# Regrouping the adapter and FFN phases into pairs of units over four shared PSUM tensors, with a new gather and scatter schedule

A Trainium2 kernel in raw Bass, reviewed for correctness before it was run.

## The reference

~~~python
import numpy as np
import jax
import jax.numpy as jnp
def _softmax(x, axis=-1):
    return jax.nn.softmax(x, axis=axis)
def _gelu(x):
    return jax.nn.gelu(x, approximate=True)
def _silu(x):
    return jax.nn.silu(x)
def _sigmoid(x):
    return jax.nn.sigmoid(x)
def _layernorm(x, axis=-1, eps=1e-05):
    m = jnp.mean(x, axis=axis, keepdims=True)
    v = jnp.var(x, axis=axis, keepdims=True)
    return (x - m) / jnp.sqrt(v + eps)
def _scatter_add(tgt, idx, src, axis=0):
    return tgt.at[idx].add(src)
def _segment_sum(src, seg, n):
    return jax.ops.segment_sum(src, seg, n)
kernel_name = 'mk_adaln_ffn_d1_seqx_r4_86e2f0'
def setup_inputs(seed: int=0):
    np.random.seed(seed)
    _w = jnp.asarray
    def _rec_inputs():
        import jax
        import jax.numpy as jnp
        _rk = jax.random.key(seed)
        x = -7.109e-05 + 0.9999 * jax.random.normal(jax.random.fold_in(_rk, 1), (8, 256, 1024), jnp.float32)
        _lenS = 256 - jax.random.randint(jax.random.fold_in(_rk, 7), (8,), 0, max(1, 256 // 4) + 1, jnp.int32)
        _lenS2 = 256 - jax.random.randint(jax.random.fold_in(_rk, 8), (8,), 0, max(1, 256 // 4) + 1, jnp.int32)
        itok_B_0_15 = jax.random.randint(jax.random.fold_in(_rk, 11), (8,), 0, 16, jnp.int32)
        return (x, itok_B_0_15)
    x, itok_B_0_15 = _rec_inputs()
    def _L0_cond_setup():
        import jax, jax.numpy as jnp
        import numpy as np
        MAX_LORAS = 16
        IN, OUT = (1024, 1024)
        B, S = (8, 512)
        key = jax.random.key(seed)
        k1, k2, k3 = jax.random.split(key, 3)
        x = jax.random.normal(k1, (B, S, IN), dtype=jnp.float32)
        adapter_ids = jax.random.randint(k2, (B,), 0, MAX_LORAS)
        weight = jax.random.normal(k3, (MAX_LORAS, OUT, IN), dtype=jnp.float32) * 0.02
        return {'x': x, 'adapter_ids': adapter_ids, 'weight': weight}
    _L0_cond_all = _L0_cond_setup()
    _L0_cond_in = {k: v for k, v in _L0_cond_all.items() if k in ('weight',)}
    del _L0_cond_all
    def _L0_ffn_setup():
        import jax, jax.numpy as jnp
        import numpy as np
        B, L, H, Dh, M = (4, 512, 16, 64, 256)
        D = H * Dh
        key = jax.random.key(seed)
        kx, ku, kd, kp = jax.random.split(key, 4)
        x = jax.random.normal(kx, (B, L, D), dtype=jnp.float32)
        up = jax.random.normal(ku, (H, Dh, M), dtype=jnp.float32)
        down = jax.random.normal(kd, (H, M, Dh), dtype=jnp.float32)
        perm = jax.random.permutation(kp, D)
        return {'x': x, 'up': up, 'down': down, 'perm': perm}
    _L0_ffn_all = _L0_ffn_setup()
    _L0_ffn_in = {k: v for k, v in _L0_ffn_all.items() if k in ('up', 'down', 'perm')}
    del _L0_ffn_all
    return {'x': x, 'itok_B_0_15': itok_B_0_15, 'L0_cond_weight': _L0_cond_in['weight'], 'L0_ffn_up': _L0_ffn_in['up'], 'L0_ffn_down': _L0_ffn_in['down'], 'L0_ffn_perm': _L0_ffn_in['perm']}
def reference(x, itok_B_0_15, L0_cond_weight, L0_ffn_up, L0_ffn_down, L0_ffn_perm):
    import jax
    import jax.numpy as jnp
    def _L0_cond_ref(x, adapter_ids, weight):
        import jax, jax.numpy as jnp
        import numpy as np
        MAX_LORAS = 16
        IN, OUT = (1024, 1024)
        B, S = (8, 512)
        w = weight[adapter_ids]
        return jnp.einsum('bsi,boi->bso', x, w)
    def _L0_ffn_ref(x, up, down, perm):
        import jax, jax.numpy as jnp
        import numpy as np
        B, L, H, Dh, M = (4, 512, 16, 64, 256)
        D = H * Dh
        b, l, Dm = x.shape
        h, d = (up.shape[0], up.shape[1])
        unperm = jnp.argsort(perm)
        t = x.reshape(b * l, Dm)
        t = t[:, perm]
        t = t.reshape(b * l, h, d)
        t = jnp.einsum('bhd,hdm->bhm', t, up)
        t = jax.nn.gelu(t, approximate=False)
        t = jnp.einsum('bhm,hmd->bhd', t, down)
        t = t.reshape(b * l, h * d)
        t = t[:, unperm]
        out = t.reshape(b, l, Dm)
        return out
    x = x + _L0_ffn_ref(_L0_cond_ref(x, itok_B_0_15, L0_cond_weight), L0_ffn_up, L0_ffn_down, L0_ffn_perm)
    return x
_drawn_inputs = setup_inputs
def setup_inputs(seed=0):
    import zlib
    import numpy as np
    out = dict(_drawn_inputs(seed))
    spreads = {}
    factors = {}
    for name, (base, spread) in spreads.items():
        noise = np.random.default_rng([zlib.crc32(name.encode()), seed]).standard_normal(out[name].shape)
        drawn = base * np.exp(spread * noise) if base else spread * noise
        out[name] = jnp.asarray(drawn.astype(out[name].dtype))
    for name, factor in factors.items():
        out[name] = (out[name] * factor).astype(out[name].dtype)
    return out
~~~

## The kernel before

This version passed the check below.

~~~python
from contextlib import ExitStack
import numpy as np
import concourse.bass as bass
from concourse import mybir
F32 = mybir.dt.float32
F32R = mybir.dt.float32r
I32 = mybir.dt.int32
ALU = mybir.AluOpType
ACT = mybir.ActivationFunctionType
P = 128
B, S, D = 8, 256, 1024
NW = 16
H, DH, M = 16, 64, 256
KT = D // P
OU = 256
OT = OU // P
LPB = D // OU
BC = 2
CH = B // BC
TOK = BC * S
LU = BC * LPB
FU = H // 2
MT = M // P
HALF = KT // 2
NL = B * LPB
NF = CH * FU
FIRST = [(0, 1), (1, 3), (3, 5), (5, KT)]
PIECES = len(FIRST)
X_BY_ACT = 2
WARM = 4
WRAW, WS, XS = 4, 2, 2
YS, TG, SS, HS, XR = 4, 6, 2, 2, 10
SKEW = 11
STEPS = NF + SKEW
UP_STEPS = (7, 8)
UP_HEADS = FU // len(UP_STEPS)
UP_AFTER, DOWN_AFTER = 5, 6
ROWS_AHEAD, LAG = 3, 5
def build(nc, x_cols, x_rows, w, up, down, perm, ids, out_rows):
    y_rows = nc.dram_tensor("y_rows", [CH * D, TOK], F32, kind="Internal").ap()
    ctx = ExitStack()
    with ctx:
        def sb(name, shape, dt):
            return ctx.enter_context(nc.sbuf_tensor(name, shape, dt))
        def pb(name, shape):
            return ctx.enter_context(nc.psum_tensor(name, shape, F32))
        def sem(name):
            return ctx.enter_context(nc.semaphore(name))
        ones = sb("ones", [P, TOK], F32)
        idx = sb("idx", [P, CH, FU], I32)
        w_raw = sb("w_raw", [P, WRAW, KT, OU], F32)
        w_hi = sb("w_hi", [P, WS, KT, OU], F32R)
        w_lo = sb("w_lo", [P, WS, KT, OU], F32R)
        x_raw = sb("x_raw", [P, KT, S], F32)
        x_hi = sb("x_hi", [P, XS, KT, S], F32R)
        x_lo = sb("x_lo", [P, XS, KT, S], F32R)
        up_hi = sb("up_hi", [P, FU, M], F32R)
        up_lo = sb("up_lo", [P, FU, M], F32R)
        down_sb = sb("down_sb", [P, H, MT, DH], F32)
        y_out = sb("y_out", [P, YS, OT, S], F32)
        t_raw = sb("t_raw", [P, TG, TOK], F32)
        t_hi = sb("t_hi", [P, SS, TOK], F32R)
        t_lo = sb("t_lo", [P, SS, TOK], F32R)
        hidden = sb("hidden", [P, HS, MT, 2, TOK], F32)
        rows = sb("rows", [P, XR, TOK], F32)
        up_raw = hidden[:, 0, :, :, :].rearrange("p m h t -> p (m h t)").rearrange("p (f m) -> p f m", f=FU)
        ps_y = [pb(f"ps_y{i}", [P, OT, S]) for i in range(2)]
        ps_up = [pb(f"ps_up{m}", [P, 2, TOK]) for m in range(MT)]
        ps_dn = [pb(f"ps_dn{i}", [P, TOK]) for i in range(2)]
        perm_in = sem("perm_in")
        first_w_in = [sem(f"first_w_in{n}") for n in range(PIECES)]
        first_x_in = [sem(f"first_x_in{n}") for n in range(PIECES)]
        second_w_in = [sem(f"second_w_in{n}") for n in range(2)]
        w_in = [sem(f"w_in{i}") for i in range(WRAW)]
        x_in = sem("x_in")
        up_in = sem("up_in")
        down_in = sem("down_in")
        y_parked = [sem(f"y_parked{i}") for i in range(YS)]
        t_in = [sem(f"t_in{i}") for i in range(TG)]
        rows_in = [sem(f"rows_in{i}") for i in range(XR)]
        out_written = [sem(f"out_written{i}") for i in range(XR)]
        ones_set = sem("ones_set")
        first_w_hi = sem("first_w_hi")
        first_w_lo = sem("first_w_lo")
        first_x_hi = sem("first_x_hi")
        first_x_lo = sem("first_x_lo")
        idx_ready = sem("idx_ready")
        w_hi_done = sem("w_hi_done")
        w_lo_done = sem("w_lo_done")
        x_hi_done = sem("x_hi_done")
        x_lo_done = sem("x_lo_done")
        up_hi_done = sem("up_hi_done")
        up_lo_done = sem("up_lo_done")
        lora_done = sem("lora_done")
        y_copied = sem("y_copied")
        t_hi_done = sem("t_hi_done")
        t_lo_done = sem("t_lo_done")
        up_done = sem("up_done")
        gelu_done = sem("gelu_done")
        down_done = sem("down_done")
        added = sem("added")
        block = ctx.enter_context(nc.Block(no_gpsimd_drain=True))
        def lora_of(n):
            return n if n < NL else None
        def ffn_of(n):
            return n - SKEW if n >= SKEW else None
        def w_landed(g):
            return 16 * (g // WRAW + (g % WRAW > 1))
        @block.sync
        def _(sp):
            def adapter_of(b):
                return sp.value_load(ids[0:1, b:b + 1], min_val=0, max_val=NW - 1)
            def w_rows(adapter, i, k):
                return w[bass.ds(adapter * LPB + i, 1), :, k, :].rearrange("a p k o -> (a p) k o")
            def load_w(g, adapter):
                if g == WRAW:
                    sp.wait_ge(first_w_lo, PIECES)
                elif g > WRAW:
                    sp.wait_ge(w_lo_done, 2 * (g - WRAW))
                sp.dma_start(w_raw[:, g % WRAW, :, :], w_rows(adapter, g % LPB, slice(0, KT))).then_inc(w_in[g % WRAW], 16)
            def load_x(b):
                if b == 1:
                    sp.wait_ge(first_x_lo, PIECES)
                else:
                    sp.wait_ge(x_lo_done, b - 1)
                sp.dma_start(x_raw[:, :, :], x_cols[b, :, :, :]).then_inc(x_in, 16)
            adapter = adapter_of(0)
            for n in range(PIECES):
                k = slice(*FIRST[n])
                sp.dma_start(w_raw[:, 0, k, :], w_rows(adapter, 0, k)).then_inc(first_w_in[n], 16)
                if n + 1 >= X_BY_ACT and n + 1 < PIECES:
                    k = slice(*FIRST[n + 1])
                    sp.dma_start(x_raw[:, k, :], x_cols[0, :, k, :]).then_inc(first_x_in[n + 1], 16)
            for n in range(2):
                k = slice(n * HALF, (n + 1) * HALF)
                sp.dma_start(w_raw[:, 1, k, :], w_rows(adapter, 1, k)).then_inc(second_w_in[n], 16)
            for g in range(2, NL):
                if g % LPB == 0:
                    adapter = adapter_of(g // LPB)
                load_w(g, adapter)
                if g % LPB == 3 and g // LPB + 1 < B:
                    load_x(g // LPB + 1)
                if g == UP_AFTER:
                    sp.dma_start(up_raw[:, :, :], up).then_inc(up_in, 16)
                if g == DOWN_AFTER:
                    sp.dma_start(down_sb[:, :, :, :], down).then_inc(down_in, 16)
        @block.gpsimd
        def _(pool):
            pool.dma_start(idx[:, 0, :], perm).then_inc(perm_in, 16)
            pool.wait_ge(perm_in, 16)
            for chunk in range(1, CH):
                nc.gpsimd.tensor_scalar(idx[:, chunk, :], idx[:, 0, :], D * chunk, None, ALU.add).then_inc(idx_ready, 1)
            pool.wait_ge(idx_ready, CH - 1)
            def rows_of(f):
                return bass.IndirectOffsetOnAxis(ap=idx[:, f // FU, f % FU:f % FU + 1], axis=0)
            def gather_t(f):
                chunk = f // FU
                if f % FU == 0:
                    for s in range(YS):
                        pool.wait_ge(y_parked[s], 16 * (LU // YS) * (chunk + 1))
                if f >= TG:
                    pool.wait_ge(t_lo_done, f - TG + 1)
                nc.gpsimd.indirect_dma_start(t_raw[:, f % TG, :], None, y_rows[0:D * (chunk + 1), :],
                                             rows_of(f)).then_inc(t_in[f % TG], 16)
            def gather_rows(f):
                if f >= XR:
                    pool.wait_ge(out_written[f % XR], 16 * (f // XR))
                nc.gpsimd.indirect_dma_start(rows[:, f % XR, :], None, x_rows, rows_of(f)).then_inc(rows_in[f % XR], 16)
            def scatter(f):
                pool.wait_ge(added, f + 1)
                nc.gpsimd.indirect_dma_start(out_rows, rows_of(f), rows[:, f % XR, :], None).then_inc(out_written[f % XR], 16)
            pool.wait_ge(lora_done, LU - 2)
            for f in range(ROWS_AHEAD):
                gather_rows(f)
            for f in range(NF):
                gather_t(f)
                if f + ROWS_AHEAD < NF:
                    gather_rows(f + ROWS_AHEAD)
                if f >= LAG:
                    scatter(f - LAG)
            for f in range(NF - LAG, NF):
                scatter(f)
            for s in range(XR):
                pool.wait_ge(out_written[s], 16 * ((NF - 1 - s) // XR + 1))
        @block.scalar
        def _(act):
            def w_high(g):
                if g == 1:
                    act.wait_ge(second_w_in[0], 16)
                else:
                    act.wait_ge(w_in[g % WRAW], w_landed(g))
                if g >= WS:
                    act.wait_ge(lora_done, g - WS + 1)
                for n in range(2):
                    k = slice(n * HALF, (n + 1) * HALF)
                    if g == 1 and n == 1:
                        act.wait_ge(second_w_in[1], 16)
                    nc.scalar.activation(w_hi[:, g % WS, k, :], w_raw[:, g % WRAW, k, :], ACT.Copy).then_inc(w_hi_done, 1)
            def x_high(b):
                act.wait_ge(x_in, 16 * b)
                if b >= XS:
                    act.wait_ge(lora_done, LPB * (b - XS + 1))
                nc.scalar.activation(x_hi[:, b % XS, :, :], x_raw[:, :, :], ACT.Copy).then_inc(x_hi_done, 1)
            def up_high(n):
                f = slice(n * UP_HEADS, (n + 1) * UP_HEADS)
                act.wait_ge(up_in, 16)
                nc.scalar.activation(up_hi[:, f, :], up_raw[:, f, :], ACT.Copy).then_inc(up_hi_done, 1)
            def y_copy(g):
                act.wait_ge(lora_done, g + 1)
                if g >= YS:
                    act.wait_ge(y_parked[g % YS], 16 * (g // YS))
                if g == 0:
                    nc.scalar.activation(y_out[:, 0, 0, :], ps_y[0][:, 0, :], ACT.Copy)
                    nc.scalar.activation(y_out[:, 0, 1, :], ps_dn[0][:, 0:S], ACT.Copy).then_inc(y_copied, 1)
                else:
                    nc.scalar.activation(y_out[:, g % YS, :, :], ps_y[g % 2][:, :, :], ACT.Copy).then_inc(y_copied, 1)
            def y_park(g):
                row = (g // LU) * D + (g % LPB) * OU
                tok = (g // LPB % BC) * S
                act.wait_ge(y_copied, g + 1)
                act.dma_start(y_rows[row:row + OU, tok:tok + S].rearrange("(o p) s -> p o s", o=OT),
                              y_out[:, g % YS, :, :]).then_inc(y_parked[g % YS], 16)
            def t_high(f):
                act.wait_ge(t_in[f % TG], 16 * (f // TG + 1))
                if f >= SS:
                    act.wait_ge(up_done, MT * (f - SS + 1))
                nc.scalar.activation(t_hi[:, f % SS, :], t_raw[:, f % TG, :], ACT.Copy).then_inc(t_hi_done, 1)
            def gelu(f):
                if f == 0:
                    act.wait_ge(up_lo_done, len(UP_STEPS))
                if f >= HS:
                    act.wait_ge(down_done, f - HS + 1)
                for m in range(MT):
                    act.wait_ge(up_done, MT * f + m + 1)
                    nc.scalar.activation(hidden[:, f % HS, m, :, :], ps_up[m][:, :, :], ACT.Gelu).then_inc(gelu_done, 1)
            for n in range(X_BY_ACT):
                k = slice(*FIRST[n])
                act.dma_start(x_raw[:, k, :], x_cols[0, :, k, :]).then_inc(first_x_in[n], 16)
            def first_x_high(n):
                k = slice(*FIRST[n])
                act.wait_ge(first_x_in[n], 16)
                nc.scalar.activation(x_hi[:, 0, k, :], x_raw[:, k, :], ACT.Copy).then_inc(first_x_hi, 1)
            def first_w_high(n):
                k = slice(*FIRST[n])
                act.wait_ge(first_w_in[n], 16)
                nc.scalar.activation(w_hi[:, 0, k, :], w_raw[:, 0, k, :], ACT.Copy).then_inc(first_w_hi, 1)
            for n in range(X_BY_ACT):
                first_x_high(n)
            first_w_high(0)
            for n in range(1, PIECES):
                if n >= X_BY_ACT:
                    first_x_high(n)
                first_w_high(n)
            for n in range(STEPS):
                g, f = lora_of(n), ffn_of(n)
                if g is not None:
                    if g + 1 < NL:
                        w_high(g + 1)
                    if g % LPB == 1 and g // LPB + 1 < B:
                        x_high(g // LPB + 1)
                    if g in UP_STEPS:
                        up_high(UP_STEPS.index(g))
                if n + 1 == SKEW:
                    t_high(0)
                elif f is not None and f + 1 < NF:
                    t_high(f + 1)
                if g is not None:
                    y_copy(g)
                    y_park(g)
                if f is not None:
                    gelu(f)
        @block.vector
        def _(dve):
            def w_low(g):
                for n in range(2):
                    k = slice(n * HALF, (n + 1) * HALF)
                    dve.wait_ge(w_hi_done, 2 * (g - 1) + n + 1)
                    nc.vector.tensor_tensor(w_lo[:, g % WS, k, :], w_raw[:, g % WRAW, k, :],
                                            w_hi[:, g % WS, k, :].bitcast(F32), ALU.subtract).then_inc(w_lo_done, 1)
            def x_low(b):
                dve.wait_ge(x_hi_done, b)
                nc.vector.tensor_tensor(x_lo[:, b % XS, :, :], x_raw[:, :, :], x_hi[:, b % XS, :, :].bitcast(F32),
                                        ALU.subtract).then_inc(x_lo_done, 1)
            def up_low(n):
                f = slice(n * UP_HEADS, (n + 1) * UP_HEADS)
                dve.wait_ge(up_hi_done, n + 1)
                nc.vector.tensor_tensor(up_lo[:, f, :], up_raw[:, f, :], up_hi[:, f, :].bitcast(F32),
                                        ALU.subtract).then_inc(up_lo_done, 1)
            def t_low(f):
                dve.wait_ge(t_hi_done, f + 1)
                nc.vector.tensor_tensor(t_lo[:, f % SS, :], t_raw[:, f % TG, :], t_hi[:, f % SS, :].bitcast(F32),
                                        ALU.subtract).then_inc(t_lo_done, 1)
            def add_x(f):
                dve.wait_ge(rows_in[f % XR], 16 * (f // XR + 1))
                dve.wait_ge(down_done, f + 1)
                nc.vector.tensor_tensor(rows[:, f % XR, :], ps_dn[f % 2][:, :], rows[:, f % XR, :], ALU.add).then_inc(added, 1)
            def first_x_low(n):
                k = slice(*FIRST[n])
                dve.wait_ge(first_x_hi, n + 1)
                nc.vector.tensor_tensor(x_lo[:, 0, k, :], x_raw[:, k, :], x_hi[:, 0, k, :].bitcast(F32),
                                        ALU.subtract).then_inc(first_x_lo, 1)
            def first_w_low(n):
                k = slice(*FIRST[n])
                dve.wait_ge(first_w_hi, n + 1)
                nc.vector.tensor_tensor(w_lo[:, 0, k, :], w_raw[:, 0, k, :], w_hi[:, 0, k, :].bitcast(F32),
                                        ALU.subtract).then_inc(first_w_lo, 1)
            nc.vector.memset(ones[:, :], 1.0).then_inc(ones_set, 1)
            for n in range(X_BY_ACT):
                first_x_low(n)
            first_w_low(0)
            for n in range(1, PIECES):
                if n >= X_BY_ACT:
                    first_x_low(n)
                first_w_low(n)
            for n in range(STEPS):
                g, f = lora_of(n), ffn_of(n)
                if f is not None and f > 1:
                    add_x(f - 2)
                if g is not None:
                    if g + 1 < NL:
                        w_low(g + 1)
                    if g % LPB == 1 and g // LPB + 1 < B:
                        x_low(g // LPB + 1)
                    if g in UP_STEPS:
                        up_low(UP_STEPS.index(g))
                if n + 1 == SKEW:
                    t_low(0)
                elif f is not None and f + 1 < NF:
                    t_low(f + 1)
            add_x(NF - 2)
            add_x(NF - 1)
        @block.tensor
        def _(pe):
            def warm():
                pe.wait_ge(ones_set, 1)
                for n in range(WARM):
                    nc.tensor.matmul(ps_up[0][:, 0, :], ones[:, 0:P], ones[:, :], start=True, stop=True)
            def first_lora_unit():
                accs = (ps_y[0][:, 0, :], ps_dn[0][:, 0:S])
                for n in range(PIECES):
                    ks = range(*FIRST[n])
                    pe.wait_ge(first_x_hi, n + 1)
                    pe.wait_ge(first_w_hi, n + 1)
                    for o, acc in enumerate(accs):
                        col = slice(o * P, (o + 1) * P)
                        for k in ks:
                            nc.tensor.matmul(acc, w_hi[:, 0, k, col], x_hi[:, 0, k, :], start=(k == 0), stop=False)
                    pe.wait_ge(first_x_lo, n + 1)
                    pe.wait_ge(first_w_lo, n + 1)
                    for o, acc in enumerate(accs):
                        col = slice(o * P, (o + 1) * P)
                        for k in ks:
                            nc.tensor.matmul(acc, w_hi[:, 0, k, col], x_lo[:, 0, k, :], start=False, stop=False)
                            last = nc.tensor.matmul(acc, w_lo[:, 0, k, col], x_hi[:, 0, k, :], start=False, stop=(k == KT - 1))
                last.then_inc(lora_done, 1)
            def lora_unit(g):
                b, ws = g // LPB, g % WS
                xs = b % XS
                if g % LPB == 0:
                    pe.wait_ge(x_lo_done, b)
                if g >= 2:
                    pe.wait_ge(y_copied, g - 1)
                for o in range(OT):
                    col = slice(o * P, (o + 1) * P)
                    acc = ps_y[g % 2][:, o, :]
                    for k in range(KT):
                        if o == 0 and k % HALF == 0:
                            pe.wait_ge(w_lo_done, 2 * (g - 1) + k // HALF + 1)
                        nc.tensor.matmul(acc, w_hi[:, ws, k, col], x_hi[:, xs, k, :], start=(k == 0), stop=False)
                        nc.tensor.matmul(acc, w_hi[:, ws, k, col], x_lo[:, xs, k, :], start=False, stop=False)
                        last = nc.tensor.matmul(acc, w_lo[:, ws, k, col], x_hi[:, xs, k, :], start=False, stop=(k == KT - 1))
                last.then_inc(lora_done, 1)
            def up_unit(f):
                if f == 0:
                    pe.wait_ge(up_lo_done, len(UP_STEPS))
                pe.wait_ge(t_lo_done, f + 1)
                ts = f % SS
                for m in range(MT):
                    col = slice(m * P, (m + 1) * P)
                    if f > 0:
                        pe.wait_ge(gelu_done, MT * (f - 1) + m + 1)
                    for h in range(2):
                        own = slice(h * DH, (h + 1) * DH)
                        nc.tensor.matmul(ps_up[m][:, h, :], up_hi[own, f % FU, col], t_hi[own, ts, :], start=True, stop=False)
                    for h in range(2):
                        own = slice(h * DH, (h + 1) * DH)
                        nc.tensor.matmul(ps_up[m][:, h, :], up_hi[own, f % FU, col], t_lo[own, ts, :], start=False, stop=False)
                    for h in range(2):
                        own = slice(h * DH, (h + 1) * DH)
                        last = nc.tensor.matmul(ps_up[m][:, h, :], up_lo[own, f % FU, col], t_hi[own, ts, :], start=False, stop=True)
                    last.then_inc(up_done, 1)
            def down_unit(f):
                if f == 0:
                    pe.wait_ge(down_in, 16)
                if f > 1:
                    pe.wait_ge(added, f - 1)
                for m in range(MT):
                    pe.wait_ge(gelu_done, MT * f + m + 1)
                    for h in range(2):
                        last = nc.tensor.matmul(ps_dn[f % 2][h * DH:(h + 1) * DH, :], down_sb[:, 2 * (f % FU) + h, m, :],
                                                hidden[:, f % HS, m, h, :], start=(m == 0), stop=(m == MT - 1))
                last.then_inc(down_done, 1)
            warm()
            for n in range(STEPS):
                g, f = lora_of(n), ffn_of(n)
                if g == 0:
                    first_lora_unit()
                elif g is not None:
                    lora_unit(g)
                if f is not None:
                    up_unit(f)
                    if f > 0:
                        down_unit(f - 1)
            down_unit(NF - 1)
def kernel(x, itok_B_0_15, L0_cond_weight, L0_ffn_up, L0_ffn_down, L0_ffn_perm):
    import concourse.bacc as bacc
    from concourse.bass_utils import run_bass_kernel_spmd
    x, w = np.asarray(x), np.asarray(L0_cond_weight)
    up, down = np.asarray(L0_ffn_up), np.asarray(L0_ffn_down)
    perm, ids = np.asarray(L0_ffn_perm), np.asarray(itok_B_0_15)
    arrays = {
        "x_cols": x.reshape(B, S, KT, P).transpose(0, 3, 2, 1),
        "x_rows": x.reshape(CH, BC, S, D).transpose(0, 3, 1, 2).reshape(CH * D, TOK),
        "w": w.reshape(NW * LPB, OU, KT, P).transpose(0, 3, 2, 1),
        "up": up.reshape(FU, 2, DH, M).transpose(1, 2, 0, 3).reshape(P, FU, M),
        "down": down.reshape(H, MT, P, DH).transpose(2, 0, 1, 3),
        "perm": perm.reshape(FU, P).T,
        "ids": ids.reshape(1, B),
    }
    arrays = {n: np.ascontiguousarray(a) for n, a in arrays.items()}
    nc = bacc.Bacc("TRN2", target_bir_lowering=False, num_devices=1)
    aps = [nc.dram_tensor(n, a.shape, mybir.dt.from_np(a.dtype), kind="ExternalInput").ap() for n, a in arrays.items()]
    out = nc.dram_tensor("out_rows", [CH * D, TOK], F32, kind="ExternalOutput").ap()
    build(nc, *aps, out)
    got = run_bass_kernel_spmd(nc, [arrays], core_ids=[0]).results[0]["out_rows"]
    return got.reshape(CH, D, BC, S).transpose(0, 2, 3, 1).reshape(B, S, D)
~~~

## The change

The change makes TensorE work in groups: two adapter units, then two up-projection units, then two down-projection units of the previous pair, so that evacuations and splits hide behind longer matmul bursts. The separate adapter, up and down PSUM tensors become four two-bank tensors `ps[0..3]`, whose roles swap with the parity of the group. `hidden` grows to four slots, `rows` shrinks to eight, and the warm-up `ones` borrows `rows[:, 0, :]` to make room. ScalarE, VectorE and GpSimd are reordered to follow the same groups, with `t_high`/`t_low` running one pair ahead once the adapter units are finished.

~~~diff
--- before.py
+++ after.py
@@ -28,15 +28,16 @@
 PIECES = len(FIRST)
 X_BY_ACT = 2
 WARM = 4
 WRAW, WS, XS = 4, 2, 2
-YS, TG, SS, HS, XR = 4, 6, 2, 2, 10
-SKEW = 11
-STEPS = NF + SKEW
-UP_STEPS = (7, 8)
-UP_HEADS = FU // len(UP_STEPS)
-UP_AFTER, DOWN_AFTER = 5, 6
-ROWS_AHEAD, LAG = 3, 5
+YS, TG, SS, HS, XR = 4, 6, 2, 4, 8
+PAIR, LEAD = 2, 6
+L_GROUPS = NL // PAIR
+PAIRS = NF // PAIR
+GROUPS = PAIRS + LEAD + 1
+UP_GROUPS = (4, 5)
+UP_HEADS = FU // len(UP_GROUPS)
+UP_AFTER, DOWN_AFTER = 7, 9
 def build(nc, x_cols, x_rows, w, up, down, perm, ids, out_rows):
     y_rows = nc.dram_tensor("y_rows", [CH * D, TOK], F32, kind="Internal").ap()
     ctx = ExitStack()
     with ctx:
@@ -45,9 +46,8 @@
         def pb(name, shape):
             return ctx.enter_context(nc.psum_tensor(name, shape, F32))
         def sem(name):
             return ctx.enter_context(nc.semaphore(name))
-        ones = sb("ones", [P, TOK], F32)
         idx = sb("idx", [P, CH, FU], I32)
         w_raw = sb("w_raw", [P, WRAW, KT, OU], F32)
         w_hi = sb("w_hi", [P, WS, KT, OU], F32R)
         w_lo = sb("w_lo", [P, WS, KT, OU], F32R)
@@ -62,12 +62,11 @@
         t_hi = sb("t_hi", [P, SS, TOK], F32R)
         t_lo = sb("t_lo", [P, SS, TOK], F32R)
         hidden = sb("hidden", [P, HS, MT, 2, TOK], F32)
         rows = sb("rows", [P, XR, TOK], F32)
+        ones = rows[:, 0, :]
         up_raw = hidden[:, 0, :, :, :].rearrange("p m h t -> p (m h t)").rearrange("p (f m) -> p f m", f=FU)
-        ps_y = [pb(f"ps_y{i}", [P, OT, S]) for i in range(2)]
-        ps_up = [pb(f"ps_up{m}", [P, 2, TOK]) for m in range(MT)]
-        ps_dn = [pb(f"ps_dn{i}", [P, TOK]) for i in range(2)]
+        ps = [pb(f"ps{i}", [P, 2, TOK]) for i in range(4)]
         perm_in = sem("perm_in")
         first_w_in = [sem(f"first_w_in{n}") for n in range(PIECES)]
         first_x_in = [sem(f"first_x_in{n}") for n in range(PIECES)]
         second_w_in = [sem(f"second_w_in{n}") for n in range(2)]
@@ -99,12 +98,28 @@
         gelu_done = sem("gelu_done")
         down_done = sem("down_done")
         added = sem("added")
         block = ctx.enter_context(nc.Block(no_gpsimd_drain=True))
-        def lora_of(n):
-            return n if n < NL else None
-        def ffn_of(n):
-            return n - SKEW if n >= SKEW else None
+        def lora_of(j):
+            return range(PAIR * j, PAIR * (j + 1)) if j < L_GROUPS else range(0)
+        def up_of(j):
+            return range(PAIR * (j - LEAD), PAIR * (j - LEAD + 1)) if 0 <= j - LEAD < PAIRS else range(0)
+        def down_of(j):
+            return range(PAIR * (j - LEAD - 1), PAIR * (j - LEAD)) if 0 <= j - LEAD - 1 < PAIRS else range(0)
+        def up_banks(f, m):
+            j = f // PAIR + LEAD
+            return ps[2 * ((j + f) % 2) + m]
+        def down_bank(f):
+            j = f // PAIR + LEAD + 1
+            return ps[2 * (j % 2)][:, f % 2, :]
+        def y_bank(g, o):
+            if g == 0 and o == 1:
+                return ps[0][:, 0, 0:S]
+            return ps[2 * ((g // PAIR + 1) % 2) + 1][:, g % 2, o * S:(o + 1) * S]
+        def y_banks(g):
+            return ps[2 * ((g // PAIR + 1) % 2) + 1][:, g % 2, :].rearrange("p (o s) -> p o s", o=OT)
+        def split_ahead(j):
+            return L_GROUPS - 1 <= j and j + 1 - LEAD < PAIRS
         def w_landed(g):
             return 16 * (g // WRAW + (g % WRAW > 1))
         @block.sync
         def _(sp):
@@ -168,19 +183,18 @@
                 nc.gpsimd.indirect_dma_start(rows[:, f % XR, :], None, x_rows, rows_of(f)).then_inc(rows_in[f % XR], 16)
             def scatter(f):
                 pool.wait_ge(added, f + 1)
                 nc.gpsimd.indirect_dma_start(out_rows, rows_of(f), rows[:, f % XR, :], None).then_inc(out_written[f % XR], 16)
-            pool.wait_ge(lora_done, LU - 2)
-            for f in range(ROWS_AHEAD):
-                gather_rows(f)
-            for f in range(NF):
-                gather_t(f)
-                if f + ROWS_AHEAD < NF:
-                    gather_rows(f + ROWS_AHEAD)
-                if f >= LAG:
-                    scatter(f - LAG)
-            for f in range(NF - LAG, NF):
-                scatter(f)
+            for p in range(-2, PAIRS + 2):
+                for f in (2 * p - 4, 2 * p - 3):
+                    if 0 <= f:
+                        scatter(f)
+                for f in (2 * p + 4, 2 * p + 5):
+                    if f < NF:
+                        gather_t(f)
+                for f in (2 * p + 2, 2 * p + 3):
+                    if 0 <= f < NF:
+                        gather_rows(f)
             for s in range(XR):
                 pool.wait_ge(out_written[s], 16 * ((NF - 1 - s) // XR + 1))
         @block.scalar
         def _(act):
@@ -209,12 +223,12 @@
                 act.wait_ge(lora_done, g + 1)
                 if g >= YS:
                     act.wait_ge(y_parked[g % YS], 16 * (g // YS))
                 if g == 0:
-                    nc.scalar.activation(y_out[:, 0, 0, :], ps_y[0][:, 0, :], ACT.Copy)
-                    nc.scalar.activation(y_out[:, 0, 1, :], ps_dn[0][:, 0:S], ACT.Copy).then_inc(y_copied, 1)
+                    nc.scalar.activation(y_out[:, 0, 0, :], y_bank(0, 0), ACT.Copy)
+                    nc.scalar.activation(y_out[:, 0, 1, :], y_bank(0, 1), ACT.Copy).then_inc(y_copied, 1)
                 else:
-                    nc.scalar.activation(y_out[:, g % YS, :, :], ps_y[g % 2][:, :, :], ACT.Copy).then_inc(y_copied, 1)
+                    nc.scalar.activation(y_out[:, g % YS, :, :], y_banks(g), ACT.Copy).then_inc(y_copied, 1)
             def y_park(g):
                 row = (g // LU) * D + (g % LPB) * OU
                 tok = (g // LPB % BC) * S
                 act.wait_ge(y_copied, g + 1)
@@ -226,14 +240,14 @@
                     act.wait_ge(up_done, MT * (f - SS + 1))
                 nc.scalar.activation(t_hi[:, f % SS, :], t_raw[:, f % TG, :], ACT.Copy).then_inc(t_hi_done, 1)
             def gelu(f):
                 if f == 0:
-                    act.wait_ge(up_lo_done, len(UP_STEPS))
+                    act.wait_ge(up_lo_done, len(UP_GROUPS))
                 if f >= HS:
                     act.wait_ge(down_done, f - HS + 1)
                 for m in range(MT):
                     act.wait_ge(up_done, MT * f + m + 1)
-                    nc.scalar.activation(hidden[:, f % HS, m, :, :], ps_up[m][:, :, :], ACT.Gelu).then_inc(gelu_done, 1)
+                    nc.scalar.activation(hidden[:, f % HS, m, :, :], up_banks(f, m)[:, :, :], ACT.Gelu).then_inc(gelu_done, 1)
             for n in range(X_BY_ACT):
                 k = slice(*FIRST[n])
                 act.dma_start(x_raw[:, k, :], x_cols[0, :, k, :]).then_inc(first_x_in[n], 16)
             def first_x_high(n):
@@ -250,26 +264,29 @@
             for n in range(1, PIECES):
                 if n >= X_BY_ACT:
                     first_x_high(n)
                 first_w_high(n)
-            for n in range(STEPS):
-                g, f = lora_of(n), ffn_of(n)
-                if g is not None:
-                    if g + 1 < NL:
-                        w_high(g + 1)
-                    if g % LPB == 1 and g // LPB + 1 < B:
-                        x_high(g // LPB + 1)
-                    if g in UP_STEPS:
-                        up_high(UP_STEPS.index(g))
-                if n + 1 == SKEW:
-                    t_high(0)
-                elif f is not None and f + 1 < NF:
-                    t_high(f + 1)
-                if g is not None:
-                    y_copy(g)
-                    y_park(g)
-                if f is not None:
+            w_high(1)
+            for j in range(GROUPS):
+                if j < L_GROUPS:
+                    for f in up_of(j):
+                        t_high(f)
+                    y_copy(PAIR * j)
+                    y_park(PAIR * j)
+                    if j + 1 < L_GROUPS:
+                        w_high(PAIR * (j + 1))
+                    if PAIR * j % LPB == 0 and PAIR * j // LPB + 1 < B:
+                        x_high(PAIR * j // LPB + 1)
+                    if j in UP_GROUPS:
+                        up_high(UP_GROUPS.index(j))
+                    y_copy(PAIR * j + 1)
+                    y_park(PAIR * j + 1)
+                for f in up_of(j):
                     gelu(f)
+                    if split_ahead(j):
+                        t_high(f + PAIR)
+                if j + 1 < L_GROUPS:
+                    w_high(PAIR * (j + 1) + 1)
         @block.vector
         def _(dve):
             def w_low(g):
                 for n in range(2):
@@ -292,9 +309,9 @@
                                         ALU.subtract).then_inc(t_lo_done, 1)
             def add_x(f):
                 dve.wait_ge(rows_in[f % XR], 16 * (f // XR + 1))
                 dve.wait_ge(down_done, f + 1)
-                nc.vector.tensor_tensor(rows[:, f % XR, :], ps_dn[f % 2][:, :], rows[:, f % XR, :], ALU.add).then_inc(added, 1)
+                nc.vector.tensor_tensor(rows[:, f % XR, :], down_bank(f), rows[:, f % XR, :], ALU.add).then_inc(added, 1)
             def first_x_low(n):
                 k = slice(*FIRST[n])
                 dve.wait_ge(first_x_hi, n + 1)
                 nc.vector.tensor_tensor(x_lo[:, 0, k, :], x_raw[:, k, :], x_hi[:, 0, k, :].bitcast(F32),
@@ -303,41 +320,43 @@
                 k = slice(*FIRST[n])
                 dve.wait_ge(first_w_hi, n + 1)
                 nc.vector.tensor_tensor(w_lo[:, 0, k, :], w_raw[:, 0, k, :], w_hi[:, 0, k, :].bitcast(F32),
                                         ALU.subtract).then_inc(first_w_lo, 1)
-            nc.vector.memset(ones[:, :], 1.0).then_inc(ones_set, 1)
+            nc.vector.memset(ones, 1.0).then_inc(ones_set, 1)
             for n in range(X_BY_ACT):
                 first_x_low(n)
             first_w_low(0)
             for n in range(1, PIECES):
                 if n >= X_BY_ACT:
                     first_x_low(n)
                 first_w_low(n)
-            for n in range(STEPS):
-                g, f = lora_of(n), ffn_of(n)
-                if f is not None and f > 1:
-                    add_x(f - 2)
-                if g is not None:
-                    if g + 1 < NL:
-                        w_low(g + 1)
-                    if g % LPB == 1 and g // LPB + 1 < B:
-                        x_low(g // LPB + 1)
-                    if g in UP_STEPS:
-                        up_low(UP_STEPS.index(g))
-                if n + 1 == SKEW:
-                    t_low(0)
-                elif f is not None and f + 1 < NF:
-                    t_low(f + 1)
-            add_x(NF - 2)
-            add_x(NF - 1)
+            for j in range(GROUPS):
+                if j > 0:
+                    for f in down_of(j - 1):
+                        add_x(f)
+                if j < L_GROUPS:
+                    w_low(PAIR * j + 1)
+                    for f in up_of(j):
+                        t_low(f)
+                    if j + 1 < L_GROUPS:
+                        w_low(PAIR * (j + 1))
+                    if PAIR * j % LPB == 0 and PAIR * j // LPB + 1 < B:
+                        x_low(PAIR * j // LPB + 1)
+                    if j in UP_GROUPS:
+                        up_low(UP_GROUPS.index(j))
+                if split_ahead(j):
+                    for f in up_of(j):
+                        t_low(f + PAIR)
+            for f in down_of(GROUPS - 1):
+                add_x(f)
         @block.tensor
         def _(pe):
             def warm():
                 pe.wait_ge(ones_set, 1)
                 for n in range(WARM):
-                    nc.tensor.matmul(ps_up[0][:, 0, :], ones[:, 0:P], ones[:, :], start=True, stop=True)
+                    nc.tensor.matmul(ps[0][:, 1, :], ones[:, 0:P], ones, start=True, stop=True)
             def first_lora_unit():
-                accs = (ps_y[0][:, 0, :], ps_dn[0][:, 0:S])
+                accs = (y_bank(0, 0), y_bank(0, 1))
                 for n in range(PIECES):
                     ks = range(*FIRST[n])
                     pe.wait_ge(first_x_hi, n + 1)
                     pe.wait_ge(first_w_hi, n + 1)
@@ -357,62 +376,74 @@
                 b, ws = g // LPB, g % WS
                 xs = b % XS
                 if g % LPB == 0:
                     pe.wait_ge(x_lo_done, b)
-                if g >= 2:
-                    pe.wait_ge(y_copied, g - 1)
+                if g >= 2 * PAIR:
+                    pe.wait_ge(y_copied, g - 2 * PAIR + 1)
+                if up_of(g // PAIR - 1):
+                    pe.wait_ge(gelu_done, MT * (up_of(g // PAIR - 1)[0] + 1))
                 for o in range(OT):
                     col = slice(o * P, (o + 1) * P)
-                    acc = ps_y[g % 2][:, o, :]
+                    acc = y_bank(g, o)
                     for k in range(KT):
                         if o == 0 and k % HALF == 0:
                             pe.wait_ge(w_lo_done, 2 * (g - 1) + k // HALF + 1)
                         nc.tensor.matmul(acc, w_hi[:, ws, k, col], x_hi[:, xs, k, :], start=(k == 0), stop=False)
                         nc.tensor.matmul(acc, w_hi[:, ws, k, col], x_lo[:, xs, k, :], start=False, stop=False)
                         last = nc.tensor.matmul(acc, w_lo[:, ws, k, col], x_hi[:, xs, k, :], start=False, stop=(k == KT - 1))
                 last.then_inc(lora_done, 1)
             def up_unit(f):
+                j, ts = f // PAIR + LEAD, f % SS
                 if f == 0:
-                    pe.wait_ge(up_lo_done, len(UP_STEPS))
+                    pe.wait_ge(up_lo_done, len(UP_GROUPS))
+                    pe.wait_ge(y_copied, PAIR * j)
                 pe.wait_ge(t_lo_done, f + 1)
-                ts = f % SS
+                if f % PAIR == 1:
+                    if f > 2 * PAIR:
+                        pe.wait_ge(added, f - PAIR - 1)
+                    if j < L_GROUPS:
+                        pe.wait_ge(y_copied, PAIR * (j + 1))
                 for m in range(MT):
                     col = slice(m * P, (m + 1) * P)
-                    if f > 0:
+                    if f % PAIR == 0 and f > 0:
                         pe.wait_ge(gelu_done, MT * (f - 1) + m + 1)
+                    if f % PAIR == 1 and f > PAIR:
+                        pe.wait_ge(gelu_done, MT * (f - 3) + m + 1)
+                    acc = up_banks(f, m)
                     for h in range(2):
                         own = slice(h * DH, (h + 1) * DH)
-                        nc.tensor.matmul(ps_up[m][:, h, :], up_hi[own, f % FU, col], t_hi[own, ts, :], start=True, stop=False)
+                        nc.tensor.matmul(acc[:, h, :], up_hi[own, f % FU, col], t_hi[own, ts, :], start=True, stop=False)
                     for h in range(2):
                         own = slice(h * DH, (h + 1) * DH)
-                        nc.tensor.matmul(ps_up[m][:, h, :], up_hi[own, f % FU, col], t_lo[own, ts, :], start=False, stop=False)
+                        nc.tensor.matmul(acc[:, h, :], up_hi[own, f % FU, col], t_lo[own, ts, :], start=False, stop=False)
                     for h in range(2):
                         own = slice(h * DH, (h + 1) * DH)
-                        last = nc.tensor.matmul(ps_up[m][:, h, :], up_lo[own, f % FU, col], t_hi[own, ts, :], start=False, stop=True)
+                        last = nc.tensor.matmul(acc[:, h, :], up_lo[own, f % FU, col], t_hi[own, ts, :], start=False, stop=True)
                     last.then_inc(up_done, 1)
             def down_unit(f):
                 if f == 0:
                     pe.wait_ge(down_in, 16)
-                if f > 1:
-                    pe.wait_ge(added, f - 1)
+                if f % PAIR == 0:
+                    j = f // PAIR + LEAD + 1
+                    last_read = MT * up_of(j)[0] + 1 if up_of(j) else MT * NF
+                    pe.wait_ge(gelu_done, last_read)
+                acc = down_bank(f)
                 for m in range(MT):
-                    pe.wait_ge(gelu_done, MT * f + m + 1)
                     for h in range(2):
-                        last = nc.tensor.matmul(ps_dn[f % 2][h * DH:(h + 1) * DH, :], down_sb[:, 2 * (f % FU) + h, m, :],
+                        last = nc.tensor.matmul(acc[h * DH:(h + 1) * DH, :], down_sb[:, 2 * (f % FU) + h, m, :],
                                                 hidden[:, f % HS, m, h, :], start=(m == 0), stop=(m == MT - 1))
                 last.then_inc(down_done, 1)
             warm()
-            for n in range(STEPS):
-                g, f = lora_of(n), ffn_of(n)
-                if g == 0:
-                    first_lora_unit()
-                elif g is not None:
-                    lora_unit(g)
-                if f is not None:
+            for j in range(GROUPS):
+                for g in lora_of(j):
+                    if g == 0:
+                        first_lora_unit()
+                    else:
+                        lora_unit(g)
+                for f in up_of(j):
                     up_unit(f)
-                    if f > 0:
-                        down_unit(f - 1)
-            down_unit(NF - 1)
+                for f in down_of(j):
+                    down_unit(f)
 def kernel(x, itok_B_0_15, L0_cond_weight, L0_ffn_up, L0_ffn_down, L0_ffn_perm):
     import concourse.bacc as bacc
     from concourse.bass_utils import run_bass_kernel_spmd
     x, w = np.asarray(x), np.asarray(L0_cond_weight)
~~~

## The check

The check is the build for the chip, then a run in the instruction-level simulator with its race detector on. The run must end, and the outputs must be finite and agree with the reference within bounds. The ways it can end:

A. it passes
B. a data race: two accesses to the same memory (SBUF, PSUM or DRAM) that nothing orders, a PSUM bank conflict among them
C. a semaphore race: a wait that different increments can meet, or an increment or clear that is not ordered with a wait and can change what the wait sees
D. deadlock or hang: instructions wait on each other for ever, whether the build finds the cycle, the simulator stops, or the run times out
E. NaN or inf turns up in an output or on the way
F. wrong values: finite, but they differ from the reference by more than the check allows
G. a read of memory that was never written or still holds another tile's data, or an access out of bounds
H. the build refuses the kernel: no space, an operand or instruction that the hardware rules do not allow, or a check of the builder such as low-precision accumulation
I. the chip stops the program with an error

## The review, before the run

**PSUM roles (highest risk).** For even j, the adapter units write `ps[3]`, even up writes `ps[0],ps[1]`, odd up writes `ps[2],ps[3]`, and down writes `ps[0]`. For odd j the halves swap: adapter `ps[1]`, even up `ps[2],ps[3]`, odd up `ps[0],ps[1]`, down `ps[2]`. Hand-overs for even j:
- Adapter on `ps[3]`: the last reader is the even gelu of j-1. `gelu_done >= MT*(up_of(j-1)[0]+1)` covers both m. Before any up work, `y_copied >= g-3` covers unit g-4 in the same bank.
- Even up on `ps[0],ps[1]`: the last readers are gelu f-1, waited for per m. The odd up of j-1 already waited for group j-1's copies and the older adds. For f=0, `y_copied >= 12` covers groups 0 to 5, including `ps[0][:,0,0:S]` from unit 0.
- Odd up on `ps[2],ps[3]`: down of j-1 used `ps[2]` for units f-5 and f-4, so `added` must reach f-3. The code waits for `f - PAIR - 1`, which is f-3. The guard `f > 2*PAIR` first fires at f=5, j=8, just after the first downs at j=7. This group's adapter results need `y_copied >= 2(j+1)`, which is present. Gelu f-3 is waited for.
- Down on `ps[0]`: `gelu_done >= MT*up_of(j)[0]+1` means gelu m=0 of the even up has read `ps[0]`. It also implies every gelu of the previous pair, so `hidden` is ready without the old per-m wait. At j=22 the wait is 64, all gelus.

The odd case mirrors this. Concurrent readers sit in other banks: VectorE never reads `ps[1]` or `ps[3]`.

**Accumulation.** Unit 0 interleaves two groups in different banks, `ps[3]` bank 0 and `ps[0]` bank 0; warm-up uses `ps[0]` bank 1. Later adapter halves share a bank but run one after the other. Down's two interleaved groups occupy different quadrants.

**Reuse in SBUF.**
- `hidden`: gelu f waits for `down_done >= f-3`, so down f-4 is finished. `up_raw` is slot 0 only, released by `up_lo_done >= 2`.
- `ones`/`rows[0]`: `gather_rows(0)` at p=-1 follows `gather_t(0)`, which waits for eight parked units. Those follow `lora_done`, hence warm-up.
- `t_hi`/`t_lo`: `t_high` waits for up f-2. `t_raw`: `gather_t` waits for `t_lo_done >= f-5`.
- `w_hi` order is 1, 2, 3, …, 31 on ScalarE and VectorE, so the counts `2*(g-1)+n+1` still match.
- `x_high(b)` at j=2(b-1) needs `lora_done >= 2j`, already met.

**GpSimd coverage.** With p from -2 to 17, gathers of t and rows and the scatters each cover 0 to 31 once. Final `out_written` is 64 per slot. `y_parked >= 32*(chunk+1)` matches two parks per slot per chunk.

**Deadlock.** Step p waits for the adds of pair p-2, at the start of VectorE group p+6. Those need rows from step p-3 and down at PE group p+5. Gather of t for pair q happens in step q-2, waiting for group q+4; it is used in group q+6, or q+5 when split ahead. The last chunk's gather, step 10, needs ScalarE group 15 and is used in group 17. `split_ahead` is true for j=15 to 20, giving t units 20 to 31 exactly once. At j=15 VectorE waits for `t_high(21)`, behind gelu 19 and up 19; up 19 needs `added >= 16`, done at that group's start. No cycle.

**Space.** SBUF is about 204 KiB plus 128 B per partition against roughly 208 KiB usable (the Trainium skill, "SBUF — State Buffer"). PSUM is 16 KiB, exactly all eight banks.

**Numerics and indices.** The arithmetic and DRAM layouts are unchanged. No removed name (`SKEW`, `LAG`, `ps_y`) is still used.

Least trusted: the `added >= f-3` wait with the parity swap in `up_unit`; the numbers close. SBUF headroom comes next.

Chances: A 86%, B 5%, C 1%, D 3%, E 0.5%, F 1.5%, G 0.5%, H 2%, I 0.5%.

Forecast: A

## The result

The version passed the check. It also gave the right result on a Trainium2 chip.

## An earlier try

An earlier version of this change deadlocked:

~~~text
DeadlockException: Deadlock detected!
simulate(): machine quiescent with 8 timeline(s) still parked — deadlock:
  core 0 I-1046: parked on SemWait { wait: SyncWait { sync_type: semaphore, id: 160, ant_name: Some("up_done"), wait_mode: sem_ge_imm, wait_value: Some(7), wait_reg: None }, receive_overhead_ns: 8 }
  core 0 I-1048: parked on DeviceAcquire { device: Engine { engine: Activation, component: WAIT_STAGE }, role: OTHER, parts: DeviceParts { mask: 65535, mode: 0 } }
  core 0 I-1050: parked on DeviceAcquire { device: Engine { engine: Activation, component: WAIT_STAGE }, role: OTHER, parts: DeviceParts { mask: 65535, mode: 0 } }
  core 0 I-1527: parked on SemWait { wait: SyncWait { sync_type: semaphore, id: 162, ant_name: Some("down_done"), wait_mode: sem_ge_imm, wait_value: Some(1), wait_reg: None }, receive_overhead_ns: 7 }
  core 0 I-1529: parked on DeviceAcquire { device: Engine { engine: DVE, component: WAIT_STAGE }, role: OTHER, parts: DeviceParts { mask: 65535, mode: 0 } }
  core 0 I-2628: parked on SemWait { wait: SyncWait { sync_type: semaphore, id: 163, ant_name: Some("added"), wait_mode: sem_ge_imm, wait_value: Some(1), wait_reg: None }, receive_overhead_ns: 12 }
[cut]
~~~

From that version to this one:

~~~diff
--- before.py
+++ after.py
@@ -398,8 +398,8 @@
                     pe.wait_ge(y_copied, PAIR * j)
                 pe.wait_ge(t_lo_done, f + 1)
                 if f % PAIR == 1:
-                    if f > PAIR:
-                        pe.wait_ge(added, f - PAIR)
+                    if f > 2 * PAIR:
+                        pe.wait_ge(added, f - PAIR - 1)
                     if j < L_GROUPS:
                         pe.wait_ge(y_copied, PAIR * (j + 1))
                 for m in range(MT):
~~~

## Why

**The wait that an earlier try got wrong.** For unit f = 2q+1, TensorE runs this order in group j = q+6: two adapter units while j < 16, then up f-1, up f, down f-3, down f-2. The earlier try had, before up f, `pe.wait_ge(added, f - PAIR)`, that is `added` ≥ f-2. That count includes the add of unit f-3, whose down unit stands later in the same TensorE group.

The first trip under its guard `f > PAIR` is f = 3, j = 7, where the order is up 2, up 3, down 0, down 1. The printed waits fit this trip:
- TensorE stands in up 3 at `added` ≥ 1, in front of down 0.
- VectorE stands in `add_x(0)` at `down_done` ≥ 1, at the start of its group 8.
- ScalarE stands in `gelu(3)` at `up_done` ≥ 7, which is `MT * f + m + 1` for m = 0.

Up 3 waits for the add, the add waits for down 0, and down 0 is queued behind up 3. ScalarE is only a victim.

**Why the present count is enough and not too much.** `pe.wait_ge(added, f - PAIR - 1)` asks for f-3 adds, that is units 0 to f-4. The downs of group j-1 are f-5 and f-4, so every required down lies earlier in TensorE order. The same count is what safety needs. `down_bank` put those two units in the two banks of the tensor that `up_banks(f, 0)` now overwrites: `ps[2]` for even j, `ps[0]` for odd j.

One count lower would no longer demand the add of unit f-4 from this bank. While j < 16, VectorE's `t_low(f)` also stands behind that add in its own stream. From j = 16 the split runs a group ahead, so the `added` wait carries the order (not run).

The guard matters less: at f = 3 the new expression is 0, which holds at once. The threshold removed the cycle.

**The other bank hand-overs.**
- The adapter of group j reuses the tensor that the even gelu of group j-1 read for m = 1. `pe.wait_ge(gelu_done, MT * (up_of(g // PAIR - 1)[0] + 1))` covers both m, and `y_copied` ≥ g-3 covers the unit two groups back in the same bank.
- Down reuses the tensor that the even gelu of its own group read for m = 0. `last_read = MT * up_of(j)[0] + 1` is exactly that gelu. It also exceeds the count for both `hidden` units of the pair, so dropping the per-m wait was sound. In group 22 the wait is 64.

**Buffers made smaller or shared.** `ones` lives in `rows[:, 0, :]`. `gather_rows(0)` comes at p = -1, after `gather_t(0)` at p = -2 waited for all four `y_parked` slots at 32. Those parks follow `lora_done`, which follows the warm-up matmuls in TensorE order. Moving the row gathers ahead of that wait would have let a DMA overwrite `ones` (not run). With `HS` = 4, gelu f waits for down f-4, issued in the previous group, so that wait can be met.

**What is not settled.** The runs decide the one threshold and the whole. No run removes any other wait, so which of them are necessary, rather than covered by another order, rests on reading. Two of the eight parked timelines are cut from the log.

## On a chip

The simulator pass alone left open the real timing of engines and DMAs; the Trainium skill ("PSUM — Partial Sum Buffer") says colliding readers can return wrong data near the edge of the overlap even without an error. This version did give the right result on a Trainium2 chip, but nothing shown says how many runs that was.

## The review in hindsight

The forecast was right. The deciding step was the hand-over line for the odd up units: "so `added` must reach f-3. The code waits for `f - PAIR - 1`, which is f-3." The review then checked that the awaited downs come earlier: the guard "first fires at f=5, j=8, just after the first downs at j=7". Those two checks bound the count from below and from above, and the earlier try shows that one more count closes a cycle.

The review also gave this wait the least trust, which is the line where the earlier try failed. Its deadlock paragraph then followed the wait into the split-ahead region, with up 19 and `added >= 16`.

One small gap is real. For this wait it checked that the awaited downs come earlier at two trips only, f = 5 and f = 19. It also did not state the general limit that `added` ≥ f-2 would name a down unit later in the same TensorE group.

## What to carry to other kernels

When units are regrouped on an in-order engine, write out that engine's order for one group and test every reuse wait from both sides: together with the waits already passed or beside it, it must cover the last reader of the bank, and whatever the counted work needs from the waiting engine must already stand earlier in that engine's stream. Check the first trip on which the guard fires, with real numbers. In the earlier try a threshold one too high there, asking for an add whose down unit was queued behind the waiter, stopped the whole kernel.
